# A change to a kernel

A Trainium2 kernel in raw Bass. Each change is traced through the code before it is run; then its result is given, and at the end why.

## The inputs

From the reference program:

~~~python
kernel_name = 'mk_audio_tower_d1_tok_audfeat1024_r4_abd26c'
~~~

The reference program's inputs, by name, type and shape:

~~~text
x: float32 [16, 2048, 64]
L0_tok_W: float32 [1024, 256]
L0_tok_b: float32 [256]
L0_tok_gamma: float32 [1024]
L0_tok_beta: float32 [1024]
L0_attn_W_q: float32 [512, 256]
L0_attn_W_k: float32 [512, 256]
L0_attn_W_v: float32 [256, 256]
L0_attn_W_alpha_w: float32 [512, 256]
L0_attn_W_alpha_b: float32 [512]
L0_attn_W_o: float32 [256, 256]
L0_ffn_w_red: float32 [256, 16]
L0_ffn_wg: float32 [8, 16]
L0_ffn_W1: float32 [8, 256, 512]
L0_ffn_b1: float32 [8, 512]
L0_ffn_W2: float32 [8, 512, 256]
L0_ffn_b2: float32 [8, 256]
~~~

## The kernel

This version passes the check below. Parts that the changes do not touch are left out, as marked.

~~~python
from contextlib import ExitStack
import numpy as np
import concourse.bass as bass
from concourse import mybir
F32 = mybir.dt.float32
F16 = mybir.dt.float16
I32 = mybir.dt.int32
U32 = mybir.dt.uint32
ALU = mybir.AluOpType
ACT = mybir.ActivationFunctionType
AX = mybir.AxisListType.X
P = 128
B, L, DIN = 16, 2048, 64
# ... lines 14 to 19 left out
D = 256
DC = D // P
HEADS, DH = 8, 64
HD = HEADS * DH
E, FF = 8, 512
FC = FF // P
TILES = 2 * B
PAIRS = B // 2
CH = 32
NCH = 2 * P // CH
CT = P // CH
ROWC = D + 2
ROWT = ROWC + E
MIXC = D + E
SLOTS = (B * NTOK + E * (P - 1)) // P
RING = 6
ROUNDS, REST = divmod(SLOTS, RING)
LN_EPS = 1e-5
V_EPS = 1e-8
NEG = -1.0e30
OUT_OF_RANGE = 1 << 20
ROUND = 1.5 * 2 ** 23
WS = 64.0
XS = 32.0
# ... lines 44 to 50 stand in the diff
    def begin(self, n):
        self.base, self.done = n * self.per, 0
    def step(self, instruction):
        instruction.then_inc(self.sem, 1)
        self.done += 1
    def settle(self, hold=lambda engine, value: value):
        self.engine.wait_ge(self.sem, hold(self.engine, self.base + self.done))
    def end(self):
        assert self.done == self.per, (self.done, self.per)
def build(nc, x, tok_W, tok_b, tok_gamma, tok_beta, W_q, W_k, W_v, W_aw, W_ab, W_o,
          w_red, wg, W1, b1, W2, b2, out):
    with ExitStack() as ctx:
        def sb(name, shape, dt=F32):
            return ctx.enter_context(nc.sbuf_tensor(name, shape, dt))
        def sem(name):
            return ctx.enter_context(nc.semaphore(name))
        token_rows = nc.dram_tensor("token_rows", [B, NTOK, ROWC], F32, kind="Internal").ap()
# ... lines 68 to 70 left out
        banks = ctx.enter_context(nc.psum_tensor("banks", [P, 8, 512], F32))
        rows = sb("rows", [P, TILES, ROWT])
        vo = sb("vo", [P, TILES, MIXC])
        w1h = sb("w1h", [P, E * DC, FF], F16)
        w1l = sb("w1l", [P, E * DC, FF], F16)
# ... lines 76 to 79 left out
        wrg = sb("wrg", [P, DC, E])
        ident = sb("ident", [P, P])
        ones = sb("ones", [P, P])
        before = sb("before", [P, P])
# ... lines 84 to 98 left out
        early = sb("early", [P, 6272])
        wtok_h = early[:, 0:1024].bitcast(F16).rearrange("p (k d) -> p k d", k=KC)
        wtok_l = early[:, 1024:2048].bitcast(F16).rearrange("p (k d) -> p k d", k=KC)
        gT_h = early[:, 2048:2562].bitcast(F16).rearrange("p (k g) -> p k g", k=KG)
        gT_l = early[:, 2562:3076].bitcast(F16).rearrange("p (k g) -> p k g", k=KG)
        xg = early[:, 3076:4100].rearrange("p (j r) -> p j r", j=2)
        q_sb = early[:, 4100:4612]
        qk = early[:, 4612:5124]
        al = early[:, 5124:5636]
        sp = early[:, 5636:6148]
        beta_wide = early[:, 4100:5124].rearrange("p (k m) -> p k m", k=KC)
        proj = sb("proj", [P, 3072])
        wqka_h = proj[:, 0:1536].bitcast(F16).rearrange("p (c o) -> p c o", c=DC)
        wqka_l = proj[:, 1536:3072].bitcast(F16).rearrange("p (c o) -> p c o", c=DC)
        wv_h = sb("wv_h", [P, DC, D], F16)
        wv_l = sb("wv_l", [P, DC, D], F16)
        wo_h = sb("wo_h", [P, DC, MIXC], F16)
        wo_l = sb("wo_l", [P, DC, MIXC], F16)
        xn = sb("xn", [P, 2, D])
        xnT_h = sb("xnT_h", [P, DC, 2 * P], F16)
        xnT_l = sb("xnT_l", [P, DC, 2 * P], F16)
        u = sb("u", [P, DC, 2 * P])
        vT_h = sb("vT_h", [P, DC, 2 * P], F16)
        vT_l = sb("vT_l", [P, DC, 2 * P], F16)
        bias_in = early[0:2 * E, 5124:5124 + FF + D]
# ... lines 124 to 134 left out
        stage1 = sb("stage1", [P, 512])
        stage2 = sb("stage2", [P, 512])
        gam_raw = sb("gam_raw", [P, PATCH])
        bet_raw = sb("bet_raw", [P, PATCH])
        gam = sb("gam", [P, KC])
        bet = sb("bet", [P, KC])
        late = {}
        at = 0
        for name, cols in (("bT", 256), ("aT", 256), ("m", 257), ("ea", 256), ("eb", 256), ("r", 257), ("lam", 256)):
            late[name] = proj[:, at:at + cols]
            at += cols
        lam_slots = proj[:, at:at + NCH * SPAN].rearrange("p (c s) -> p c s", c=NCH)
        lam_tile = early[:, 0:4 * HEADS * SPAN].rearrange("p (k f) -> p k f", k=4)
        lam_head = early[:, 4 * HEADS * SPAN:4 * HEADS * SPAN + 2 * P]
        resp = sb("resp", [P, HEADS + 1, SPAN])
        wsum = sb("wsum", [P, 2, CH])
# ... lines 151 to 157 stand in the diff
        def over(cols):
            nonlocal at
            at += cols
            assert at <= TILES * MIXC
            return flat[:, at - cols:at]
        lg = over(256).rearrange("p (t e) -> p t e", e=E)
        oh = over(256).rearrange("p (t e) -> p t e", e=E)
        t8 = over(256).rearrange("p (t e) -> p t e", e=E)
        tot = over(256).rearrange("p (t e) -> p t e", e=E)
        cum = over(256).rearrange("p (t e) -> p t e", e=E)
        cmp8 = over(SLOTS * E).rearrange("p (i e) -> p i e", e=E)
        rt = over(32 * 4)
        mx, mw, sumexp, posf = (rt[:, 32 * i:32 * i + 32] for i in range(4))
        r8 = over(8 * 4)
        ntile, tend, tstart, _ = (r8[:, 8 * i:8 * i + 8] for i in range(4))
        slotf = over(SLOTS)
# ... lines 174 to 177 left out
        in_slot = early[:, 4096:4096 + TILES * SLOTS // 2].bitcast(F16).rearrange("p (t i) -> p t i", t=TILES)
        carried = early[:, 1536:1536 + 2 * TILES * SLOTS].bitcast(F16).rearrange("p (t v i) -> p t v i", t=TILES, v=4)
        at_place = proj[:, 0:TILES * P // 2].bitcast(F16).rearrange("p (t j) -> p t j", t=TILES)
# ... lines 181 to 187 left out
        xr = over(RING * ROWC).rearrange("p (w c) -> p w c", w=RING)
        xnD = over(D)
        xh = over(D // 2).bitcast(F16).rearrange("p (c t) -> p c t", c=DC)
        xl = over(D // 2).bitcast(F16).rearrange("p (c t) -> p c t", c=DC)
# ... lines 192 to 195 left out
        valid = sb("valid", [P, TILES])
        zeros = sb("zeros", [P, TILES])
        pad_pos = sb("pad_pos", [P, TILES])
# ... lines 199 to 204 left out
        id_parts = sb("id_parts", [P, 2, TILES], F16)
        wred_sb = sb("wred_sb", [P, DC, 16])
        wg_sb = sb("wg_sb", [E, 16])
        wg_sq = sb("wg_sq", [E, 16])
        wg_norm = sb("wg_norm", [E, 2])
        tok_b_wide = lst[:, 0:D]
        raw = flat[:, 0:16 * D].rearrange("p (o c) -> p o c", c=D)
        wraw = flat[:, 4096:6144].rearrange("p (k d) -> p k d", k=KC)
        gamma_wide = flat[:, 6144:7168].rearrange("p (k m) -> p k m", k=KC)
        wfull = rows[:].rearrange("p t c -> p (t c)")[:, 4096:6144].rearrange("p (k d) -> p k d", k=KC)
        router_T = wbd[0:16].rearrange("p k m -> p (k m)")[:, 0:D + E]
        names = """consts consts2 const_steps_p wload raw_in_0 raw_in_1 raw_in_2 raw_in_3 raw_in_4 misc_in bias_in tok_b_in factors_in tok_w_in wsplit_hi wsplit_lo
            factors_done gamma_wide_ready beta_wide_ready bias_ready colsum_ready wfull_ready tokw_hi tokw_lo tok_bias_done
            router_in router_norm router_root router_steps router_prep router_t router_centre router_weights router_mm router_done out_mm out_hi out_lo
            x_in xt_ready xt_hi xt_evac gst_done gst_moved gst_steps patch_steps patch_ready patch_root tok_done h_done ln_steps var_ready rstd_ready xn_ready
            xnt_ready xhi_done xlo_done q_ready k_ready al_ready q_copied qk_done al_copied act_steps
            ln_done sp_steps sp_done vt_ready u_steps u_done vh_done vl_done vo_ready vo_copied
# ... lines 222 to 228 stand in the diff
        s = {n: sem(n) for n in names}
        def bank(i, n=512):
            return banks[:, i, 0:n]
        def apart(engine, value):
            if not isinstance(value, int):
                value = engine.snap(engine.to_reg(value))
            engine.wait_ge(s["consts"], 1)
            return value
        block = ctx.enter_context(nc.Block())
        @block.sync
        def _(sp_):
            def load_raw(m, w):
                rows_ = 4 if m < 3 else 2
                at = 4 * m if m < 3 else 12 + 2 * (m - 3)
                sp_.dma_start(raw[:, at:at + rows_, :], w.rearrange("(o p) c -> p o c", p=P)).then_inc(s[f"raw_in_{m}"], 16)
            def load_x(b):
                if not (isinstance(b, int) and b == 0):
# ... lines 246 to 252 left out
            def load_expert_part(n):
                if not (isinstance(n, int) and n == 0):
# ... lines 255 to 268 left out
            sp_.dma_start(alpha_bias[:], W_ab.partition_broadcast(P)).then_inc(s["misc_in"], 16)
# ... lines 270 to 277 left out
            with sp_.Fori(3, B) as b:
# ... lines 279 to 295 left out
            def load_head_decays(p, first=False):
                if not first:
                    sp_.wait_ge(s["q_done"], p)
                for half in range(2):
                    sp_.dma_start(lam_head[64 * half:64 * half + 64, :],
                                  lam_by_head.rearrange("(b h) t -> b h t", h=HEADS)[2 * p + half]
                                  .unsqueeze(0).to_broadcast([NCH, HEADS, 2 * P])).then_inc(s["lam_head_in"], 16)
# ... lines 303 to 305 left out
            with sp_.Fori(1, PAIRS) as p:
# ... lines 307 to 310 left out
        def _(pe):
            mm, tr = nc.tensor.matmul, nc.tensor.transpose
            pe.wait_ge(s["consts"], 1)
            def keep_busy(n):
                for _ in range(n):
                    mm(bank(6), w1h[:, 0, 0:P], w1h[:, 0, :], start=True, stop=True)
            def column_sums():
                pe.wait_ge(s["gamma_wide_ready"], 1)
                pe.wait_ge(s["tok_w_in"], 32)
                for k in range(KC):
                    last = mm(bank(4, D), gamma_wide[:, k, :], wraw[:, k, :], start=(k == 0), stop=(k == KC - 1))
                last.then_inc(s["colsum_ready"], 1)
            def beta_row():
                pe.wait_ge(s["beta_wide_ready"], 1)
                for k in range(KC):
                    last = mm(bank(1, D), beta_wide[:, k, :], wraw[:, k, :], start=(k == 0), stop=(k == KC - 1))
                last.then_inc(s["bias_ready"], 1)
            def turn_weights(n):
                if n >= 3:
                    pe.wait_ge(s["wsplit_lo"], n - 2)
                if n < 6:
                    m, c = n // 2, n % 2
                    pe.wait_ge(s[f"raw_in_{m}"], 16)
                    for o in range(4):
                        last = tr(bank(5 + n % 3)[:, o * P:o * P + P], raw[:, 4 * m + o, c * P:c * P + P], ident[:])
                else:
                    m = n - 6
                    pe.wait_ge(s[f"raw_in_{3 + m}"], 16)
                    for c in range(DC):
                        for o in range(2):
                            last = tr(bank(5 + n % 3)[:, c * D + o * P:c * D + o * P + P],
                                      raw[:, 12 + 2 * m + o, c * P:c * P + P], ident[:])
                last.then_inc(s["wload"], 1)
            def transpose_router():
                pe.wait_ge(s["wfull_ready"], KC)
                pe.wait_ge(s["router_prep"], 1)
                for c in range(DC):
                    tr(banks[0:16, 4, c * P:c * P + P], wred_sb[:, c, :], ident[:])
                tr(banks[0:16, 4, D:D + E], wg_sb[:, :], ident[0:E, 0:E]).then_inc(s["router_t"], 1)
            def multiply_router():
                pe.wait_ge(s["router_weights"], 2)
                for c in range(DC):
                    last = mm(banks[:, 4, c * E:c * E + E], router_T[:, c * P:c * P + P], router_T[:, D:D + E],
                              start=True, stop=True)
                last.then_inc(s["router_mm"], 1)
            def multiply_out():
                pe.wait_ge(s["raw_in_4"], 16)
                pe.wait_ge(s["router_done"], 1)
                for o in range(DC):
                    for c in range(DC):
                        last = mm(banks[:, 4, o * E:o * E + E], raw[:, 14 + c, o * P:o * P + P], wrg[:, c, :],
                                  start=(c == 0), stop=(c == DC - 1))
                last.then_inc(s["out_mm"], 1)
            def transpose_x(b, j):
                if j == 0:
                    pe.wait_ge(s["x_in"], 16 * (b + 1))
                if not (isinstance(b, int) and b == 0 and j == 0):
                    pe.wait_ge(s["xt_evac"], 2 * b + j)
                for k in range(KG):
                    last = tr(bank(0)[:, k * P:k * P + P], xg[:, j, k * P:k * P + P], ident[:])
                last.then_inc(s["xt_ready"], 1)
            def tokenise(b, j):
                if j == 0:
                    pe.wait_ge(s["xt_evac"], 2 * b + 2)
                if not (isinstance(b, int) and b == 0):
                    pe.wait_ge(s["h_done"], 2 * b + j - 1)
                for half in range(2):
                    for k in range(KG):
                        if isinstance(b, int) and b == 0 and j == 0:
                            pe.wait_ge(s["tokw_lo"], KG * half + k + 1)
                        at = j * P + half
                        for x_, w in ((gT_h, wtok_h), (gT_h, wtok_l), (gT_l, wtok_h)):
                            last = mm(bank(2 + j, D), x_[:, k, at:at + P], w[:, KG * half + k, :],
# ... lines 384 to 386 left out
            def transpose_xn(b):
                if not (isinstance(b, int) and b == 0):
                    pe.wait_ge(s["xlo_done"], b)
                for j in range(2):
                    pe.wait_ge(s["xn_ready"], 2 * b + j + 1)
                    for c in range(DC):
                        last = tr(bank(1)[:, c * D + j * P:c * D + j * P + P], xn[:, j, c * P:c * P + P], ident[:])
                last.then_inc(s["xnt_ready"], 1)
            def three(dst, pairs):
                n = 3 * len(pairs)
                i = 0
                for lh, ll, rh, rl in pairs:
                    for a, c in ((lh, rh), (lh, rl), (ll, rh)):
                        last = mm(dst, a, c, start=(i == 0), stop=(i == n - 1))
                        i += 1
                return last
            def project(b, j, first=False, between=None):
                if j == 0:
                    pe.wait_ge(s["xlo_done"], b + 1)
                for m in ((1, 2, 0), (2, 0, 1))[j]:
                    rdy, free = (("q_ready", "q_copied"), ("k_ready", "qk_done"), ("al_ready", "al_copied"))[m]
# ... lines 408 to 413 left out
                    three(bank(4 + m), [(xnT_h[:, c, j * P:j * P + P], xnT_l[:, c, j * P:j * P + P],
                                         wqka_h[:, c, m * HD:m * HD + HD], wqka_l[:, c, m * HD:m * HD + HD])
                                        for c in range(DC)]).then_inc(s[rdy], 1)
            def project_v(b, first=False):
                if not first:
                    pe.wait_ge(s["u_done"], b)
                for o in range(DC):
                    last = three(bank(7)[:, o * D:o * D + D],
                                 [(wv_h[:, c, o * P:o * P + P], wv_l[:, c, o * P:o * P + P], xnT_h[:, c, :], xnT_l[:, c, :])
                                  for c in range(DC)])
                last.then_inc(s["vt_ready"], 1)
            def project_out(b):
                pe.wait_ge(s["vl_done"], b + 1)
                pe.wait_ge(s["q_copied"], 2 * b + 2)
                for j in range(2):
                    last = three(bank((4, 7)[j], MIXC),
                                 [(vT_h[:, c, j * P:j * P + P], vT_l[:, c, j * P:j * P + P], wo_h[:, c, :], wo_l[:, c, :])
                                  for c in range(DC)])
                last.then_inc(s["vo_ready"], 1)
            def step(b, first=False, ahead=2):
                if ahead >= 1:
# ... lines 435 to 441 left out
                if ahead >= 2:
                    transpose_x(b + 2, 0)
                project(b, 1, first, lambda: transpose_x(b + 2, 1) if ahead >= 2 else None)
                project_v(b, first)
                if ahead >= 1:
# ... lines 447 to 455 left out
            turn_weights(2)
            tokenise(0, 1)
            multiply_router()
            turn_weights(3)
            transpose_x(1, 0)
            for n in range(4, 7):
                turn_weights(n)
            multiply_out()
            transpose_x(1, 1)
            turn_weights(7)
            pe.wait_ge(s["wsplit_lo"], 8)
            pe.wait_ge(s["out_hi"], 1)
            pe.wait_ge(s["out_lo"], 1)
            step(0, first=True)
            with pe.Fori(1, B - 2) as b:
# ... lines 471 to 497 stand in the diff
            for k, src in enumerate((bsum, asum)):
# ... lines 499 to 509 stand in the diff
                pe.wait_ge(s["ends_ready"], apart(pe, 4 * p + k + 1))
                if k == 0 and not (isinstance(p, int) and p == 0):
                    pe.wait_ge(s["l_copied"], p)
                last = mm(bank(4, MIXC), ends[:, k, :], vo[:, 4 * p + k, :], start=(k == 0), stop=(k == 3))
                if k == 3:
                    last.then_inc(s["l_ready"], 1)
            def mix(p, k):
                t = 4 * p + k
                b2_, j = k // 2, k % 2
                if not (isinstance(p, int) and t < 2):
# ... lines 520 to 525 stand in the diff
                mm(bank(2 + k % 2, MIXC), qst[64 * b2_:64 * b2_ + 64, j * P:j * P + P], lst[64 * b2_:64 * b2_ + 64, :],
# ... lines 527 to 547 stand in the diff
            mm(bank(1, 256), ones[:], ohf, start=True, stop=True).then_inc(s["counts"], 1)
            pe.wait_ge(s["ids_ready"], 1)
            for q in range(4):
                pe.wait_ge(s["places_ready"], q + 1)
                for t in range(8 * q, 8 * q + 8):
                    last = mm(banks[:, 5, 0:4 * SLOTS], at_place[:, t, :], carried[:, t, :, :].rearrange("p v i -> p (v i)"),
                              start=(t == 0), stop=(t == TILES - 1))
            last.then_inc(s["found_ready"], 1)
            def transpose_rows(i):
                pe.wait_ge(s["xd_ready"], i + 1)
                if not (isinstance(i, int) and i == 0):
                    pe.wait_ge(s["xdl_done"], i)
                for c in range(DC):
                    last = tr(bank(2)[:, c * P:c * P + P], xnD[:, c * P:c * P + P], ident[:])
                last.then_inc(s["xdt_ready"], 1)
            def expert_of(i):
                return pe.value_load(sloti[0:1, bass.ds(i, 1)], min_val=0, max_val=E - 1)
            def up(i, e):
                pe.wait_ge(s["xdl_done"], i + 1)
                if not (isinstance(i, int) and i == 0):
                    pe.wait_ge(s["gelu_done"], i)
                for c in range(DC):
                    for x_, w in ((xh, w1h), (xh, w1l), (xl, w1h)):
                        mm(bank(0), x_[:, c, :], w[:, bass.ds(e * DC + c, 1), :].rearrange("p a b -> p (a b)"),
                           start=(c == 0 and w is w1h and x_ is xh), stop=False)
                mm(bank(0), pick_expert[:, bass.ds(e, 1), :].rearrange("p a b -> p (a b)"), bias_hl[:, 0:FF],
                   start=False, stop=True).then_inc(s["m1_ready"], 1)
            def transpose_gelu(i, w):
                pe.wait_ge(s["gelu_done"], i + 1)
                if not (isinstance(i, int) and i < 2):
                    pe.wait_ge(s["g_done"], i - 1)
                for f in range(FC):
                    last = tr(bank(4 + w)[:, f * P:f * P + P], gel[:, f * P:f * P + P], ident[:])
                last.then_inc(s["gt_ready"], 1)
            def down(i, w, e):
                pe.wait_ge(s["g_done"], i + 1)
                if not (isinstance(i, int) and i == 0):
                    pe.wait_ge(s["y_steps"], i)
                for f in range(FC):
                    for a, w_ in ((gh, w2h), (gh, w2l), (gl, w2h)):
                        mm(bank(3, D), a[:, w, f, :], w_[:, bass.ds(e * FC + f, 1), :].rearrange("p a b -> p (a b)"),
                           start=(f == 0 and w_ is w2h and a is gh), stop=False)
                mm(bank(3, D), pick_expert[:, bass.ds(e, 1), :].rearrange("p a b -> p (a b)"), bias_hl[:, FF:FF + D],
# ... lines 591 to 611 left out
            with pe.Fori(1, ROUNDS) as g:
# ... lines 613 to 618 left out
        def _(act):
            af = nc.scalar.activation
# ... lines 621 to 627 left out
            def weights_hi(n):
# ... lines 629 to 633 left out
                else:
                    dst = (wv_h[:], wo_h[:, :, 0:D])[n - 6]
                    src = src.rearrange("p (c o) -> p c o", c=DC)
                af(dst, src, ACT.Copy, scale=WS).then_inc(s["wsplit_hi"], 1)
            def out_weights_hi():
                act.wait_ge(s["out_mm"], 1)
                af(wo_h[:, :, D:MIXC], banks[:, 4, 0:DC * E].rearrange("p (c e) -> p c e", c=DC), ACT.Copy,
                   scale=WS).then_inc(s["out_hi"], 1)
            def token_weights_hi(k):
                act.wait_ge(s["wfull_ready"], k + 1)
                af(wtok_h[:, k, :], wfull[:, k, :], ACT.Copy).then_inc(s["tokw_hi"], 1)
            steps = Steps(act, s["act_steps"], 2)
            def keep_xT(b, j):
                act.wait_ge(s["xt_ready"], 2 * b + j + 1)
                if not (isinstance(b, int) and b == 0):
                    act.wait_ge(s["tok_done"], 2 * b)
                af(gT_h[:, :, j * P:j * P + P], bank(0).rearrange("p (k g) -> p k g", k=KG), ACT.Copy,
                   scale=XS).then_inc(s["xt_hi"], 1)
            def split_xn(b):
                act.wait_ge(s["xnt_ready"], b + 1)
                if not (isinstance(b, int) and b == 0):
                    act.wait_ge(s["vt_ready"], b)
                af(xnT_h[:].rearrange("p c t -> p (c t)"), bank(1), ACT.Copy).then_inc(s["xhi_done"], 1)
            def copy_q(b, j, first=False):
                act.wait_ge(s["q_ready"], 2 * b + j + 1)
                if not (first and j == 0):
                    act.wait_ge(s["qk_done"], 2 * b + j)
                af(q_sb, bank(4), ACT.Copy).then_inc(s["q_copied"], 1)
            def log_part(b, j, first=False):
                t = 2 * b + j
                steps.begin(t)
                act.wait_ge(s["al_copied"], t + 1)
                if not (first and j == 0):
                    act.wait_ge(s["sp_done"], t)
                steps.step(af(sp, al, ACT.Abs))
                steps.settle()
                steps.step(af(sp, sp, ACT.Exp, scale=-1.0))
                steps.settle()
                steps.end()
                af(sp, sp, ACT.Ln, bias=one_col[:]).then_inc(s["ln_done"], 1)
            def split_v(b):
                act.wait_ge(s["u_done"], b + 1)
                if not (isinstance(b, int) and b == 0):
                    act.wait_ge(s["vo_ready"], b)
                af(vT_h[:].rearrange("p c t -> p (c t)"), u[:].rearrange("p c t -> p (c t)"), ACT.Identity,
                   bias=minus_veps[:]).then_inc(s["vh_done"], 1)
            def keep_vo(b):
                act.wait_ge(s["vo_ready"], b + 1)
                if isinstance(b, int) and b == 0:
                    act.wait_ge(s["wsplit_lo"], 8)
                for j in range(2):
                    af(vo[:, bass.ds(2 * b + j, 1), :].rearrange("p t d -> p (t d)"), bank((4, 7)[j], MIXC), ACT.Copy,
                       scale=1.0 / WS).then_inc(s["vo_copied"], 1)
            def split_expert(n):
                act.wait_ge(s["w_in"], 32 * n + 32)
                af(w1h[:, n, :], stage1[:], ACT.Copy).then_inc(s["w_hi"], 1)
                af(w2h[:, bass.ds(2 * n, 2), :].rearrange("p q d -> p (q d)"), stage2[:], ACT.Copy).then_inc(s["w_hi"], 1)
            def step(b, first=False, ahead=2):
# ... lines 692 to 696 left out
                if ahead >= 2:
# ... lines 698 to 700 left out
                if ahead >= 2:
                    keep_xT(b + 2, 1)
                log_part(b, 1)
                if ahead >= 1:
# ... lines 705 to 709 left out
            keep_xT(0, 1)
            for k in range(KC):
                token_weights_hi(k)
            for n in range(4):
                weights_hi(n)
            keep_xT(1, 0)
            for n in range(4, 7):
                weights_hi(n)
            out_weights_hi()
            keep_xT(1, 1)
            weights_hi(7)
            act.wait_ge(s["bias_in"], 16 * 4)
            af(bias_hi, bias_in, ACT.Copy).then_inc(s["bias_split"], 1)
            split_xn(0)
            step(0, first=True)
            with act.Fori(1, B - 2) as b:
# ... lines 726 to 750 stand in the diff
                act.wait_ge(s["l_ready"], p + 1)
# ... lines 752 to 772 stand in the diff
            af(t8.rearrange("p t e -> p (t e)"), t8.rearrange("p t e -> p (t e)"), ACT.Exp).then_inc(s["r_exp"], 1)
            act.preload_act_table_set("gelu_and_others")
            def split_rows(i):
                act.wait_ge(s["xdt_ready"], i + 1)
                if not (isinstance(i, int) and i == 0):
                    act.wait_ge(s["m1_ready"], i)
                af(xh.rearrange("p c t -> p (c t)"), bank(2, D), ACT.Copy).then_inc(s["xdh_done"], 1)
            def gelu(i):
                act.wait_ge(s["m1_ready"], i + 1)
                if not (isinstance(i, int) and i == 0):
                    act.wait_ge(s["gt_ready"], i)
                af(gel, bank(0), ACT.Gelu).then_inc(s["gelu_done"], 1)
            def split_gelu(i, w):
                act.wait_ge(s["gt_ready"], i + 1)
                if not (isinstance(i, int) and i < 2):
                    act.wait_ge(s["m2_ready"], i - 1)
                af(gh[:, w].rearrange("p f t -> p (f t)"), bank(4 + w), ACT.Copy).then_inc(s["gh_done"], 1)
# ... lines 790 to 799 left out
            with act.Fori(1, ROUNDS) as g:
# ... lines 801 to 804 left out
        def _(dve):
# ... lines 806 to 811 left out
            def weights_lo(n):
# ... lines 813 to 818 left out
                src = bank(5 + n % 3) if n < 6 else bank(5 + n % 3).rearrange("p (c o) -> p c o", c=DC)
                stt(lo, src, WS, hi, ALU.mult, ALU.subtract).then_inc(s["wsplit_lo"], 1)
            def out_weights_lo():
                dve.wait_ge(s["out_hi"], 1)
                stt(wo_l[:, :, D:MIXC], banks[:, 4, 0:DC * E].rearrange("p (c e) -> p c e", c=DC), WS, wo_h[:, :, D:MIXC],
# ... lines 824 to 863 left out
            def router_turned():
                dve.wait_ge(s["router_t"], 1)
                copy(router_T[:, D:D + E], banks[0:16, 4, D:D + E]).then_inc(s["router_weights"], 1)
                nc.vector.bn_stats(sm[0:16, 0:6], banks[0:16, 4, 0:D]).then_inc(s["router_centre"], 1)
# ... lines 868 to 870 left out
                ts(router_T[:, 0:D], banks[0:16, 4, 0:D], sm[0:16, 6:7], None,
                   ALU.subtract).then_inc(s["router_weights"], 1)
            def router_weights():
                dve.wait_ge(s["router_mm"], 1)
                copy(wrg[:].rearrange("p c e -> p (c e)"), banks[:, 4, 0:DC * E]).then_inc(s["router_done"], 1)
# ... lines 876 to 885 left out
            def group_aggregates(b):
                if not (isinstance(b, int) and b == 0):
# ... lines 888 to 907 left out
            def patch_variance(b):
                if not (isinstance(b, int) and b == 0):
# ... lines 910 to 913 left out
            def hidden(b, j):
# ... lines 915 to 918 left out
                stt(rows[:, bass.ds(t, 1), 2:ROWC].rearrange("p a b -> p (a b)"), bank(2 + j, D), patch_rstd[:, j:j + 1],
                    tok_bias[:], ALU.mult, ALU.add).then_inc(s["h_done"], 1)
            def hidden_stats(b, j):
# ... lines 922 to 924 left out
                dve.wait_ge(s["h_done"], apart(dve, t + 1))
                lsteps.step(nc.vector.bn_stats(lst6[:, j], rows[:, bass.ds(t, 1), 2:ROWC].rearrange("p a b -> p (a b)")))
# ... lines 927 to 934 left out
            def hidden_normal(b, j):
                t = 2 * b + j
                dve.wait_ge(s["rstd_ready"], t + 1)
                if not (isinstance(b, int) and b == 0):
                    dve.wait_ge(s["xnt_ready"], b)
                ts(xn[:, j, :], rows[:, bass.ds(t, 1), 2:ROWC].rearrange("p a b -> p (a b)"), ln_stats[:, j, 0:1],
# ... lines 941 to 945 left out
            def split_xn(b):
                dve.wait_ge(s["xhi_done"], b + 1)
                if not (isinstance(b, int) and b == 0):
# ... lines 949 to 951 left out
            def gate_b_products(b, j):
# ... lines 953 to 955 left out
                stt(qk, bank(5), DH ** -0.5 / (WS * WS), q_sb, ALU.mult, ALU.mult).then_inc(s["qk_done"], 1)
            def gate_b(b, j):
                dve.wait_ge(s["qk_done"], 2 * b + j + 1)
                reduce(bsum[:, j, bass.ds(b * HEADS, HEADS)], qk.rearrange("p (h d) -> p h d", h=HEADS), AX, ALU.add)
            def alpha(b, j, first=False):
# ... lines 961 to 964 left out
                stt(al, bank(6), 1.0 / WS, alpha_bias[:], ALU.mult, ALU.add).then_inc(s["al_copied"], 1)
            def gate_a_terms(b, j):
# ... lines 967 to 969 left out
                dve.wait_ge(s["al_copied"], t + 1)
# ... lines 971 to 977 left out
            def guard_v(b):
                usteps.begin(b)
                dve.wait_ge(s["vt_ready"], b + 1)
                if not (isinstance(b, int) and b == 0):
# ... lines 982 to 985 left out
                stt(flat_u, bank(7), 1.0 / WS, flat_u, ALU.mult, ALU.add).then_inc(s["u_done"], 1)
            def split_v(b):
                dve.wait_ge(s["vh_done"], b + 1)
                dve.wait_ge(s["u_done"], b + 1)
                if not (isinstance(b, int) and b == 0):
# ... lines 991 to 993 left out
            def step(b, first=False, ahead=2):
# ... lines 995 to 997 left out
                if ahead >= 1:
# ... lines 999 to 1001 left out
                if ahead >= 1:
# ... lines 1003 to 1005 left out
                if ahead >= 1:
                    hidden_aggregates(0)
                if ahead >= 2:
                    group_sums(b + 2, 0)
                if ahead >= 1:
                    hidden_variance(0)
                if ahead >= 2:
                    group_sums(b + 2, 1)
                if ahead >= 1:
                    hidden(b + 1, 1)
                if ahead >= 2:
                    group_aggregates(b + 2)
                if ahead >= 1:
# ... lines 1019 to 1022 left out
                if ahead >= 1:
                    hidden_variance(1)
                if ahead >= 2:
                    patch_sums(b + 2)
                gate_b_products(b, 0)
                if ahead >= 2:
                    patch_parts()
                    split_xT(b + 2, 0)
                if ahead >= 1:
                    hidden_normal(b + 1, 1)
                gate_b(b, 0)
                if ahead >= 2:
                    patch_square()
                gate_a_terms(b, 0)
                if ahead >= 2:
# ... lines 1038 to 1040 left out
                if ahead >= 2:
                    split_xT(b + 2, 1)
                gate_b_products(b, 1)
                if ahead >= 1:
# ... lines 1045 to 1073 left out
            router_weights()
            weights_lo(3)
            hidden_aggregates(1)
            hidden_normal(0, 0)
            hidden_variance(1)
            split_xT(1, 0)
            weights_lo(4)
            hidden_normal(0, 1)
            weights_lo(5)
            patch_sums(1)
            weights_lo(6)
            patch_parts()
            out_weights_lo()
            split_xT(1, 1)
            patch_square()
            weights_lo(7)
            patch_variance(1)
            expert_biases_lo()
            dve.wait_ge(s["bias_done"], 1)
            split_xn(0)
            step(0, first=True)
            with dve.Fori(1, B - 2) as b:
                step(b)
            step(B - 2, ahead=1)
            step(B - 1, ahead=0)
            gate_b(B - 1, 1)
            gate_a_terms(B - 1, 1)
            gate_a_sum(B - 1, 1)
            T = 2 * P
            gate = Steps(dve, s["gate_steps"], 10)
            gate.begin(0)
            dve.wait_ge(s["ba_ready"], 1)
            dve.wait_ge(s["tok_done"], TILES)
            dve.wait_ge(s["al_ready"], TILES)
            gate.step(copy(late["bT"], bank(0, T)))
            gate.step(ts(late["aT"], bank(1, T), -1.0, None, ALU.mult))
            gate.step(nc.vector.memset(late["m"][:, 0:1], NEG))
            gate.step(nc.vector.memset(late["r"][:, 0:1], 0.0))
# ... lines 1112 to 1132 left out
            class Chunk:
                def __init__(self, p, k):
                    self.p, self.k, self.t = p, k, 4 * p + k
                def scan(self):
                    if not (isinstance(self.t, int) and self.t == 0):
# ... lines 1138 to 1141 left out
                def sum_heads(self):
                    dve.wait_ge(s["lam_used"], self.t + 1)
                    if not (isinstance(self.t, int) and self.t < 2):
# ... lines 1145 to 1147 left out
                def keep_ends(self):
                    k = self.k
                    col = 64 * (k // 2) + CH * (k % 2)
                    end = resp[:, 0:HEADS, CH:SPAN].rearrange("p h s -> p (h s)")
                    stt(ends[:, k, col:col + CH].rearrange("p (c h) -> p c h", c=CT), repeated(end, [P, CT, HEADS]),
                        last_row[:], mask4[:], ALU.add, ALU.mult).then_inc(s["ends_ready"], 1)
# ... lines 1154 to 1157 left out
            def head_decays(p):
                dve.wait_ge(s["lam_head_in"], 32 * p + 32)
                scan(qst[:], head_state_in[:], lam_head, 0.0, ALU.add, ALU.mult).then_inc(s["q_done"], 1)
            def slot(p, k, left):
# ... lines 1162 to 1166 left out
                row = rows[:, bass.ds(t, 1), :].rearrange("p a b -> p (a b)")
# ... lines 1168 to 1170 left out
                dve.wait_ge(s["out_ready"], t + 1)
                tt(row[:, 2:ROWT], bank(2 + k % 2, MIXC), row[:, 2:ROWT], ALU.add).then_inc(s["h2_done"], 1)
                if left >= 4 and k == 3:
                    head_decays(p + 1)
                if coming:
                    coming.sum_heads()
                dve.wait_ge(s["h2_done"], apart(dve, t + 1))
                hsteps.step(nc.vector.bn_stats(lst6[:, 0], row[:, 2:ROWC]))
                if coming:
                    coming.keep_ends()
                hsteps.settle(apart)
                hsteps.step(nc.vector.bn_aggr(stats, lst6[:, 0]))
                if left >= 4:
                    Chunk(p + 1, k).spread()
                hsteps.settle()
                hsteps.step(tt(row[:, 0:2], stats, add_eps[:], ALU.add))
                hsteps.end()
            def pair(p, left=TILES):
# ... lines 1189 to 1195 stand in the diff
                chunk.sum_heads()
                if t == 4:
                    dve.wait_ge(s["l_ready"], 1)
                chunk.keep_ends()
                if t < 4:
                    chunk.spread()
                if t == 3:
                    head_decays(0)
            pair(0)
            with dve.Fori(1, PAIRS - 2) as p:
                pair(p)
            pair(PAIRS - 2, left=7)
            pair(PAIRS - 1, left=3)
            T8 = [P, TILES, E]
            r = Steps(dve, s["r_steps"], 45)
            r.begin(0)
            dve.wait_ge(s["rstd2_ready"], TILES)
            tt(lg, rows[:, :, ROWC:ROWT], rows[:, :, 1:2].to_broadcast(T8), ALU.mult).then_inc(s["lg_scaled"], 1)
            dve.wait_ge(s["lg_scaled"], 1)
# ... lines 1215 to 1235 left out
            r.step(copy(tot.rearrange("p t e -> p (t e)"), bank(1, TILES * E)))
# ... lines 1237 to 1242 left out
            r.step(tt(over_thr, wide(cum[:, TILES - 1, :], [P, E, 32]), repeated(thr[:], [P, E, 32]), ALU.is_gt))
# ... lines 1244 to 1252 left out
            r.step(tt(flat8, bank(0, TILES * E), flat8, ALU.add))
# ... lines 1254 to 1271 left out
            TS = [P, TILES, SLOTS]
# ... lines 1273 to 1288 left out
            r.step(copy(found.rearrange("p v i -> p (v i)"), banks[:, 5, 0:4 * SLOTS]))
# ... lines 1290 to 1304 left out
            def norm_rows(i, w, g):
                dve.wait_ge(s[f"row_in_{w}"], 16 * g + 16)
                if not (isinstance(i, int) and i == 0):
                    dve.wait_ge(s["xdt_ready"], i)
                ts(xnD, xr[:, w, 2:ROWC], xr[:, w, 0:1], xr[:, w, 1:2], ALU.subtract,
                   ALU.mult).then_inc(s["xd_ready"], 1)
            def split_rows(i):
                dve.wait_ge(s["xdh_done"], i + 1)
                if not (isinstance(i, int) and i == 0):
# ... lines 1314 to 1316 left out
            def split_gelu(i, w):
                dve.wait_ge(s["gh_done"], i + 1)
                if not (isinstance(i, int) and i < 2):
# ... lines 1320 to 1322 left out
            def finish(i, w, g):
                dve.wait_ge(s["m2_ready"], i + 1)
                if not (isinstance(i, int) and i < RING):
                    dve.wait_ge(s[f"y_out_{w}"], 16 * g)
                stt(yo[:, w, :], bank(3, D), slot_score[:, bass.ds(i, 1)], xr[:, w, 2:ROWC], ALU.mult,
# ... lines 1328 to 1344 left out
            with dve.Fori(1, ROUNDS) as g:
# ... lines 1346 to 1351 left out
        def _(pool):
# ... lines 1353 to 1356 left out
            def clear(ap, value=0.0):
                made.step(g.memset(ap, value))
# ... lines 1359 to 1363 left out
            clear(ident[:])
            select(ident[:], [[-1, P]], 0, 1, NE, 1.0)
            clear(ones[:], 1.0)
            clear(minus_half[:], -0.5)
            clear(add_eps[:, 0:1])
            clear(add_eps[:, 1:2], LN_EPS)
            clear(plus_half[:], 0.5)
            clear(minus_veps[:], -V_EPS)
            clear(minus_low[:])
            select(minus_low[:], [[0, 1]], E - 1, -1, GE, -1.0)
            made.settle()
            g.memset(one_col[:], 1.0).then_inc(s["consts"], 1)
            def patch_root(b):
                pool.wait_ge(s["patch_ready"], b + 1)
                ptt(patch_rstd, patch_var, minus_half[:], ALU.pow).then_inc(s["patch_root"], 1)
# ... lines 1379 to 1384 stand in the diff
            for ap in (before, valid):
                clear(ap[:], 1.0)
            for e in range(E):
                clear(rank_w[:, e:e + 1], float(E - e))
            select(before[:], [[1, P]], -1, -1, GE, 0.0)
            for half in range(2):
                select(pick_expert[:], [[-1, E], [0, P]], -E * half, 1, NE, 1.0)
            made.settle()
            pool.wait_ge(s["router_norm"], 1)
            ptt(wg_norm[:, 1:2], wg_norm[:, 0:1], plus_half[:], ALU.pow).then_inc(s["router_root"], 1)
            patch_root(0)
            for k in range(KC):
                pool.wait_ge(s["tokw_hi"], k + 1)
                ptt(wtok_l[:, k, :], wfull[:, k, :], wtok_h[:, k, :], ALU.subtract).then_inc(s["tokw_lo"], 1)
            root(0, 0)
            root(0, 1)
            for q in range(CT):
                quad = slice(CH * q, CH * q + CH)
                clear(chunk_mask[quad, q, :], 1.0)
                clear(mask4[quad, q, :], 1.0)
                select(last_row[quad, :], [[0, 1]], -(CH - 1), 1, NE, 1.0)
                select(decay_in[quad], [[0, HEADS], [-1, SPAN]], 1, 1, NE, -1.0)
                select(decay_in[quad], [[0, HEADS], [-1, SPAN]], 2, 1, NE, 1.0)
                select(resp[quad, HEADS, :], [[-1, SPAN]], 1, 1, NE, float(HEADS))
            def expert_lo(n):
                pool.wait_ge(s["w_hi"], apart(pool, 2 * n + 1))
                ptt(w1l[:, n, :], stage1[:], w1h[:, n, :], ALU.subtract).then_inc(s["w_lo"], 1)
                pool.wait_ge(s["w_hi"], apart(pool, 2 * n + 2))
                two = lambda w: w[:, bass.ds(2 * n, 2), :].rearrange("p q d -> p (q d)")
                ptt(two(w2l), stage2[:], two(w2h), ALU.subtract).then_inc(s["w_lo"], 1)
            made.settle()
            patch_root(1)
            for q in range(2):
                half = head_state_in[64 * q:64 * q + 64, CH::CH]
                clear(half, 1.0)
                select(half, [[-HEADS, NCH - 1]], 0, 1, GE, 0.0)
                select(half, [[HEADS, NCH - 1]], HEADS - 1, -1, GE, 0.0)
            select(valid[:], [[0, B], [1, 2]], -P, 1, NE, 0.0)
            select(pad_pos[:], [[0, B], [1, 2]], -P, 1, NE, float(OUT_OF_RANGE))
            made.step(g.iota(ii[:, 0:32], pattern=[[P, 32]], base=0, channel_multiplier=0))
            made.settle()
            made.step(g.tensor_copy(thr[:], ii[:, 0:32]))
            made.settle()
            made.step(g.iota(ii[:, 0:SLOTS], pattern=[[1, SLOTS]], base=0, channel_multiplier=0))
            made.settle()
            made.step(g.tensor_copy(slot_no[:], ii[:, 0:SLOTS]))
            made.settle()
            made.step(g.tensor_copy(slot_no16[:], ii[:, 0:SLOTS]))
            made.settle()
            made.step(g.iota(ii[:, 0:P], pattern=[[1, P]], base=0, channel_multiplier=0))
# ... lines 1435 to 1437 left out
            for half, (pattern, base, cm) in enumerate((([[4, B], [2, 2]], 0, 0), ([[-1, B], [0, 2]], 1, 1))):
                made.settle()
                made.step(g.iota(ii[:, 0:TILES], pattern=pattern, base=base, channel_multiplier=cm))
                made.settle()
                last = g.tensor_copy(id_parts[:, half], ii[:, 0:TILES])
# ... lines 1443 to 1446 left out
            with pool.Fori(0, B - 2) as b:
# ... lines 1448 to 1455 left out
            def root2(t):
                pool.wait_ge(s["h2_steps"], 3 * t + 3)
                var = rows[:, bass.ds(t, 1), 1:2].rearrange("p a b -> p (a b)")
                ptt(var, var, minus_half[:, 0:1], ALU.pow).then_inc(s["rstd2_ready"], 1)
            with pool.Fori(0, TILES // 2) as h:
                root2(2 * h)
                root2(2 * h + 1)
            TS = [P, TILES, SLOTS]
# ... lines 1464 to 1479 left out
            with pool.Fori(0, ROUNDS - 1) as g_:
# ... lines 1481 to 1507 left out
~~~

## The check

Each version is built for the chip and then run in the instruction-level simulator with its race detector on. The run must end, and the outputs must be finite and agree with the reference within bounds. A version can fail by a data race, a semaphore race, a deadlock, NaN or inf, wrong values, a read of memory that it has not written, or a refusal by the build. The simulator fills memory that was never written with NaN and refuses most reads of bytes that still belong to an earlier tile.

## Change 1, to the kernel above

~~~diff
--- before.py
+++ after.py
@@ -44,7 +44,7 @@
 TOK_S2 = (XS * WS) ** 2
 SPAN = CH + 1
 EVEN = 112
-GATE_FILL = 4
+GATE_FILL = 6
 class Steps:
     def __init__(self, engine, sem, per):
         self.engine, self.sem, self.per = engine, sem, per
@@ -151,7 +151,7 @@
         wbd = sb("wbd", [P, 4, P])
         ends = sb("ends", [P, 4, P])
         qst = sb("qst", [P, 2 * P])
-        hT = early[:, 1536:3584].rearrange("p (w f) -> p w f", w=4)
+        hT = early[:, 1536:2560].rearrange("p (w f) -> p w f", w=4)
         lst = sb("lst", [P, MIXC])
         flat = vo[:].rearrange("p t d -> p (t d)")
         at = 0
@@ -222,7 +222,7 @@
             w_in w_hi w_lo
             ba_ready gate_steps gate_exp gate_args lam_done lam_slots_done lam_out
             lam_in_0 lam_in_1 lam_in_2 lam_in_3 lam_used wsum_ready ends_ready es_ready l_ready l_copied out_ready h2_done h2_steps rstd2_ready
-            ht_ready ht_copied hg_ready hg_done lg_scaled lam_head_in q_done
+            ht_ready ht_copied lg_scaled lam_head_in q_done
             r_steps r_args r_exp oh_ready counts route_ready slot_ids_ready experts_ready in_slot_ready ids_ready places_ready found_ready table_in bias_split bias_done
             row_in_0 row_in_1 row_in_2 row_in_3 row_in_4 row_in_5 xd_ready xdt_ready xdh_done xdl_done m1_ready gelu_done gt_ready gh_done g_done
             m2_ready y_steps y_done y_out_0 y_out_1 y_out_2 y_out_3 y_out_4 y_out_5""".split()
@@ -471,27 +471,16 @@
                 step(b)
             step(B - 2, ahead=1)
             step(B - 1, ahead=0)
-            def transpose_h(h):
-                if h >= 2:
-                    pe.wait_ge(s["ht_copied"], h - 1)
-                for j in range(2):
-                    for c in range(DC):
-                        last = tr(bank(5 + h % 2)[:, j * D + c * P:j * D + c * P + P],
-                                  rows[:, 2 * h + j, 2 + c * P:2 + c * P + P], ident[:])
+            def transpose_h(t):
+                if t >= 2:
+                    pe.wait_ge(s["ht_copied"], t - 1)
+                for c in range(DC):
+                    last = tr(bank((5, 7)[t % 2])[:, c * P:c * P + P], rows[:, t, 2 + c * P:2 + c * P + P], ident[:])
                 last.then_inc(s["ht_ready"], 1)
-            def hidden_logits(h):
-                pe.wait_ge(s["ht_copied"], h + 1)
-                for j in range(2):
-                    t = 2 * h + j
-                    for c in range(DC):
-                        last = mm(banks[:, 2, t * E:t * E + E], hT[:, h % 4, j * D + c * P:j * D + c * P + P], wrg[:, c, :],
-                                  start=(c == 0), stop=(c == DC - 1))
-                last.then_inc(s["hg_ready"], 1)
-            pe.wait_ge(s["h_done"], TILES)
-            pe.wait_ge(s["qk_done"], TILES)
-            pe.wait_ge(s["al_copied"], TILES)
-            transpose_h(0)
-            transpose_h(1)
+            def hidden_logits(t):
+                pe.wait_ge(s["ht_copied"], t + 1)
+                for c in range(DC):
+                    mm(bank(2 + t % 2)[:, D:MIXC], hT[:, t % 4, c * P:c * P + P], wrg[:, c, :], start=False, stop=False)
             pe.wait_ge(s["sp_done"], TILES)
             pe.wait_ge(s["xt_evac"], TILES)
             pe.wait_ge(s["xlo_done"], B)
@@ -499,11 +488,10 @@
                 for j in range(2):
                     last = tr(banks[:, k, j * P:j * P + P], src[:, j, :], ident[:])
             last.then_inc(s["ba_ready"], 1)
-            for h in range(B):
-                hidden_logits(h)
-                if h + 2 < B:
-                    transpose_h(h + 2)
             project_out(B - 1)
+            pe.wait_ge(s["h_done"], TILES)
+            pe.wait_ge(s["u_done"], B)
+            transpose_h(0)
             with pe.Fori(0, GATE_FILL):
                 keep_busy(8)
             def chunk_end(p, k):
@@ -520,6 +508,7 @@
                     pe.wait_ge(s["h2_done"], t - 1)
                 pe.wait_ge(s["es_ready"], t + 1)
                 mm(bank(2 + k % 2, MIXC), wbd[:, k, :], vo[:, t, :], start=True, stop=False)
+                hidden_logits(t)
                 if k == 0:
                     pe.wait_ge(s["q_done"], p + 1)
                     pe.wait_ge(s["l_copied"], p + 1)
@@ -527,21 +516,20 @@
                    start=False, stop=True).then_inc(s["out_ready"], 1)
             def pair(p, ahead=True):
                 for k in range(4):
-                    keep_busy(2)
+                    keep_busy(1)
                     mix(p, k)
                     if ahead:
                         chunk_end(p + 1, k)
+                    if 4 * p + k + 2 < TILES:
+                        transpose_h(4 * p + k + 2)
             pe.wait_ge(s["consts2"], 1)
             pe.wait_ge(s["gate_steps"], 2)
             pe.wait_ge(s["vo_copied"], TILES)
-            pe.wait_ge(s["hg_done"], 1)
-            pe.wait_ge(s["u_done"], B)
+            transpose_h(1)
             for k in range(4):
                 chunk_end(0, k)
-            pair(0)
-            with pe.Fori(1, PAIRS - 1) as p:
-                pair(p)
-            pair(PAIRS - 1, ahead=False)
+            for p in range(PAIRS):
+                pair(p, ahead=p < PAIRS - 1)
             pe.wait_ge(s["oh_ready"], 1)
             ohf = oh.rearrange("p t e -> p (t e)")
             mm(bank(0, 256), before[:], ohf, start=True, stop=True)
@@ -726,25 +714,11 @@
                 step(b)
             step(B - 2, ahead=1)
             step(B - 1, ahead=0)
-            def keep_hT(h):
-                act.wait_ge(s["ht_ready"], h + 1)
-                if h >= 4:
-                    act.wait_ge(s["hg_ready"], h - 3)
-                af(hT[:, h % 4, :], bank(5 + h % 2), ACT.Copy).then_inc(s["ht_copied"], 1)
-            for h in range(4):
-                keep_hT(h)
             act.wait_ge(s["gate_args"], 1)
             af(late["ea"], late["ea"], ACT.Exp).then_inc(s["gate_exp"], 1)
             act.wait_ge(s["gate_args"], 2)
             af(late["eb"], late["eb"], ACT.Exp).then_inc(s["gate_exp"], 1)
-            keep_hT(4)
-            keep_hT(5)
             split_v(B - 1)
-            for h in range(6, B):
-                keep_hT(h)
-            act.wait_ge(s["hg_ready"], B)
-            af(rows[:, :, ROWC:ROWT], banks[:, 2, 0:TILES * E].rearrange("p (t e) -> p t e", e=E), ACT.Copy
-               ).then_inc(s["hg_done"], 1)
             keep_vo(B - 1)
             split_expert(B - 1)
             def keep_ends(p):
@@ -752,21 +726,40 @@
                 if not (isinstance(p, int) and p == 0):
                     act.wait_ge(s["out_ready"], 4 * p)
                 af(lst[:], bank(4, MIXC), ACT.Copy).then_inc(s["l_copied"], 1)
+            def keep_hT(t, w):
+                act.wait_ge(s["ht_ready"], t + 1)
+                if not (isinstance(t, int) and t < 4):
+                    act.wait_ge(s["out_ready"], t - 3)
+                af(hT[:, w, :], bank((5, 7)[w % 2], D), ACT.Copy).then_inc(s["ht_copied"], 1)
             def store_rows(b, j):
                 act.wait_ge(s["rstd2_ready"], 2 * b + j + 1)
                 for start, stop in ((0, P),) if j == 0 else ((0, EVEN), (EVEN, NTOK - P)):
                     act.dma_start(token_rows[b, j * P + start:j * P + stop],
                                   rows[start:stop, bass.ds(2 * b + j, 1), 0:ROWC].rearrange("p a b -> p (a b)")
                                   ).then_inc(s["table_in"], 16)
+            keep_hT(0, 0)
+            keep_hT(1, 1)
             keep_ends(0)
+            keep_hT(2, 2)
+            keep_hT(3, 3)
             store_rows(0, 0)
+            keep_hT(4, 0)
             store_rows(0, 1)
-            with act.Fori(1, PAIRS) as p:
+            with act.Fori(1, PAIRS - 1) as p:
+                keep_ends(p)
+                keep_hT(4 * p + 1, 1)
                 store_rows(2 * p - 1, 0)
-                keep_ends(p)
+                keep_hT(4 * p + 2, 2)
                 store_rows(2 * p - 1, 1)
+                keep_hT(4 * p + 3, 3)
                 store_rows(2 * p, 0)
+                keep_hT(4 * p + 4, 0)
                 store_rows(2 * p, 1)
+            keep_ends(PAIRS - 1)
+            for k in range(1, 4):
+                keep_hT(TILES - 4 + k, k)
+            store_rows(B - 2, 0)
+            store_rows(B - 2, 1)
             store_rows(B - 1, 0)
             store_rows(B - 1, 1)
             act.wait_ge(s["r_args"], 1)
@@ -1189,7 +1182,6 @@
                 for k in range(4):
                     slot(p, k, left - k)
             dve.wait_ge(s["consts2"], 1)
-            dve.wait_ge(s["hg_done"], 1)
             for t in range(5):
                 chunk = Chunk(t // 4, t % 4)
                 chunk.scan()
@@ -1379,6 +1371,7 @@
             def root(b, j):
                 pool.wait_ge(s["var_ready"], 2 * b + j + 1)
                 ptt(ln_root[:, j, 1:2], ln_root[:, j, 0:1], minus_half[:, 0:1], ALU.pow).then_inc(s["rstd_ready"], 1)
+            clear(rows[:, :, ROWC:ROWT])
             for ap in (chunk_mask, mask4, last_row, decay_in, resp, zeros, pad_pos,
                        head_state_in, wsum, pick_expert, ends):
                 clear(ap[:])
~~~

### Trace

1. The diff, hunk by hunk.
 - GATE_FILL goes from 4 to 6: filler matmuls on bank 6.
 - `hT` shrinks to early[:,1536:2560], four slots of 256.
 - `hg_ready` and `hg_done` are dropped.
 - PE: transposes go one tile at a time through banks 5 and 7. The logits are added into bank 2 or 3, columns D:MIXC, inside the mix group. Waits on qk_done and al_copied go; h_done and u_done move after `project_out`.
 - `pair` is unrolled in Python, with keep_busy(1).
 - ACT: `keep_hT` is per tile. The block copying logits into rows is gone. The store loop is now `Fori(1, PAIRS - 1)` with a tail.
 - DVE: the hg_done wait is gone.
 - Pool: `clear(rows[:, :, ROWC:ROWT])` is added.

2. Is the accumulation sound? `wbd` × `vo` has start=True over all 264 columns. It clears the bank's bits, overwrites, and sets them. The logits matmuls carry start=False on columns 256:264 and so add. The qst matmul adds and stops. Since `tr` goes to banks 5 and 7, no other start touches bank 2 or 3 in between. The eight columns end as mix plus h·wrg, which the DVE adds onto `row[:, 2:ROWT]`. The sum is right only if the row tail holds zero beforehand.

3. Bank 5 after the qk_done wait is removed. PE still waits `sp_done` ≥ 32. On DVE, `gate_b(B - 1, 1)` waits qk_done ≥ 32 before `gate_a_terms` and `gate_a_sum` for the last tile, and gate_a_terms waits al_copied ≥ 32. The last sp_done can only follow ln_done of that tile, so banks 5 and 6 are free. Bank 7 is guarded by `vo_copied` ≥ TILES ahead of `transpose_h(1)`.

4. Does the smaller hT overlap live data? lam_tile takes 4·8·33 = 1056 columns and lam_head ends at 1312, below 1536. The wtok_l and gT_h bytes are read by PE before its transpose_h(0) and by DVE before xt_evac, which PE waits at TILES. The later `carried` view starts at 1536. `root2(31)` and DVE's rstd2_ready ≥ 32 both follow out_ready 32, so hT has been read by then.

5. hT and PSUM slot reuse. keep_hT(4) waits out_ready ≥ 1, and slot 0 was read by mix(0). transpose_h(2) waits ht_copied ≥ 1 for bank 5; transpose_h(3) waits ≥ 2 for bank 7. In the loop at p=3, keep_hT(13) waits out_ready ≥ 10, which follows mix(9), the last user of slot 1. keep_hT(16,0) waits ≥ 13. The tail handles 29, 30 and 31 in slots 1, 2 and 3.

6. Can PE and ACT block each other in a middle trip? For p=3, keep_ends(3) needs l_ready 4 from chunk_end(3,3), after mix(11), which needs ht_copied 12. ACT has already finished keep_hT(12). The later store_rows(6,1) waits rstd2_ready 14, tile 13, whose hT copy stands earlier in the same body. No cycle appears.

7. Does every batch still get stored? Before the loop: b=0. The body stores b=2p−1 and 2p, and now p=1..6:

| p | b stored |
|---|---|
| 1 | 1, 2 |
| 3 | 5, 6 |
| 6 | 11, 12 |

The tail stores `B - 2` = 14 and `B - 1` = 15. The old loop reached p=7 and gave 13 and 14. Batch 13 is now never stored. Each batch has three DMAs, 48 counts, so `table_in` ends at 720 instead of 768.

8. Consequence of step 7. The reader of token_rows and its wait on table_in are in the left-out pool lines. A wait for the full 768 hangs; a smaller wait lets the gather read unwritten DRAM rows of batch 13. Either way the version is broken, late in the run.

9. The added clear: who else owns those bytes? ROWT = 258 + 8 = 266, so tile t's tail is flat columns 266t+258 to 266t+266. `wfull` is the rows tensor, flat 4096:6144. Tile 15's tail is 4248:4256; tile 16's is 4514:4522; tile 22's is 6110:6118. Eight tails, tiles 15 to 22, lie inside wfull.

10. Is the clear ordered with the wfull accesses? Pool issues it straight after the `consts` increment and before `pool.wait_ge(s["router_norm"], 1)`. Nothing the pool waits on up to there names `wfull_ready`. ACT reads wfull in `token_weights_hi` after wfull_ready, and pool reads it after tokw_hi. The writer of wfull is in left-out lines. Waiting for consts does not cover the clear, which comes later. The only pool signals between the clear and the wfull reads are router_root and patch_root. Those serve the router norm and the patch scale, which the token weights need not wait for. Without one of them in front of the wfull write, two engines write the same SBUF bytes with nothing between them.

11. What if the writer does wait on one of those? Then wfull lands after the zeros, and `hidden` rewrites only columns 2:ROWC. The ACT copy that used to overwrite the tails is removed, so tiles 15 to 22 would start with weight values in their logits. In the other order the zeros damage the token weights. No order gives right data.

12. Is the clear ordered with the later DVE add? `made.settle()` and the DVE wait on consts2 close that side. The clear also adds one step to `made`; its `per` and any `end()` are in left-out lines, so no verdict rests on the assertion.

13. Weighing. Two independent faults stand: the clear aliasing wfull in the prologue, and batch 13's missing store at the end. The first is met much earlier, and its printed side shows a pool write with no wait against the wfull traffic. The forecast is a data race on SBUF between the pool clear and wfull. If unseen waits order those, the hang on table_in is the next likely failure.

Verdict before the run: it fails with a data race (chance of passing: 2 in 100).

### Result

The version deadlocked.

~~~text
DeadlockException: Deadlock detected!
simulate(): machine quiescent with 12 timeline(s) still parked — deadlock:
  The program has branches, so an instruction said to be still to come may never run.
  Core 0: PL is stuck at I-5484 (EventSemaphore, just before kernel.py:1461): table_in (Sem215) is 720 and must be >= 768. Everything found on this core that adds to it has run; ACT I-3596 (DMACopy, kernel.py:737) is the last in program order.
  Core 0: SP is stuck at I-5656 (EventSemaphore): barrier_Pool_Activation_PE_DVE_SP_release (Sem97) is 0 and must be >= 1. PL I-5659 (EventSemaphore) would add 4, but comes 92 instructions after I-5484, where PL is stuck.
  Core 0: DVE is stuck at I-4869 (TensorScalarPtr, kernel.py:1301): row_in_0 (Sem218) is 0 and must be >= 16. PL I-5487 (DMACopy, kernel.py:1461) would add 16, but comes 2 instructions after I-5484, where PL is stuck; 2 more instructions would add to it.
  Core 0: PE is stuck at I-1400 (Matmult, kernel.py:549): xd_ready (Sem224) is 0 and must be >= 1
~~~

## Trying a fix

Steps 7 and 8 found it: batch 13's three DMAs leave `table_in` at 720, 48 below the 768 where PL waits. The tail must store `B - 3`. Steps 9 and 11 found a second fault: the row-tail clear must follow every `wfull` access, tracked by `tokw_lo`.

~~~diff
--- before.py
+++ after.py
@@ -759,4 +759,6 @@
             for k in range(1, 4):
                 keep_hT(TILES - 4 + k, k)
+            store_rows(B - 3, 0)
+            store_rows(B - 3, 1)
             store_rows(B - 2, 0)
             store_rows(B - 2, 1)
@@ -1372,5 +1374,4 @@
                 pool.wait_ge(s["var_ready"], 2 * b + j + 1)
                 ptt(ln_root[:, j, 1:2], ln_root[:, j, 0:1], minus_half[:, 0:1], ALU.pow).then_inc(s["rstd_ready"], 1)
-            clear(rows[:, :, ROWC:ROWT])
             for ap in (chunk_mask, mask4, last_row, decay_in, resp, zeros, pad_pos,
                        head_state_in, wsum, pick_expert, ends):
@@ -1392,4 +1393,6 @@
             root(0, 0)
             root(0, 1)
+            pool.wait_ge(s["tokw_lo"], KC)
+            clear(rows[:, :, ROWC:ROWT])
             for q in range(CT):
                 quad = slice(CH * q, CH * q + CH)
~~~

Three more DMAs bring `table_in` to 768, after all `keep_hT` calls, so no copy waits on them. The moved clear follows ACT's and Pool's reads of `wfull`, and later `made.settle()` calls still complete it before, likely, `consts2`; the step count is unchanged. The remaining risk is an unseen use of `rows` in left-out lines, or a fault in routing that the deadlock hid. Passing is likely. Chance of passing: 84 in 100.

The patched version passed the check.

The run confirms that the gap at batch 13 in the stores is closed: `table_in` is met, and the outputs agree with the reference; the patched version was not run on a chip. The patch cures the fault. It gives up the interleaving of batch 13's stores with `keep_hT(TILES - 4 + k, k)`; they could also stand inside that loop. The moved clear and its `tokw_lo` wait were not tested alone. Its safety against other uses of `rows` rests on left-out lines.

## Why change 1 failed

The deciding rule comes from the code and the message: a wait is met only if its increments are issued. Before the change, the loop's last trip, p = 7, stored batches 13 and 14, and only batch 15 was left to the tail. A chip would hang as well, since no instruction supplies the last 48; the Trainium skill's page "Debugging Trainium Hangs" lists unsatisfiable semaphore waits as a cause.

The trace in hindsight. Steps 7 and 8 found the cause with the right numbers. Step 13 ranked it second. It put first a race whose other party was unproved: step 10 itself says "The writer of wfull is in left-out lines", then treats the lack of a printed ordering as a race. Step 10 is also wrong that `router_root` and `patch_root` are the only pool signals between the clear and the `wfull` reads: `clear` goes through `made.step`, which increments a semaphore for each instruction, the clear included. The run reported no race before the deadlock. The printed stores already fixed the 48-count loss on every schedule, and 768 was the passing kernel's total, all of which a reader of every batch's rows needs. A certain loss should have outranked a possible race.

The overlap in step 9 is correct: tails of tiles 15 to 22 lie in `wfull`. Step 11's weights left in those tails, or zeros in the token weights, is likely, but no run reached an output comparison with the clear in its first place. The patched version does not have this overlap in time with the printed reads: `clear(rows[:, :, ROWC:ROWT])` now follows the pool's own `wfull` reads and its `tokw_hi` waits, which also cover ACT's reads. The kernel before the change had no such clear; an ACT copy filled the tails.

To carry over. When a loop with offset indices such as `2 * p - 1` is shortened and its last trip written out by hand, list every index stored and multiply out the semaphore total against the old one. Rank such a certain shortfall above a race whose other access is not printed.
